# A change to a kernel

A Trainium2 kernel in raw Bass for eight cores. Each change is traced through the code before it is run; then its result is given, and at the end why.

## The inputs

From the reference program:

~~~python
kernel_name = 'mk_adj_seq_d4_adj_r2_3fea8d'
~~~

The reference program's inputs, by name, type and shape, before any split over the cores:

~~~text
x: float32 [8, 1024, 256]
adj: int32 [8, 1024, 1024]
L0_gnn_ln1_g: float32 [256]
L0_gnn_ln1_b: float32 [256]
L0_gnn_ln2_g: float32 [256]
L0_gnn_ln2_b: float32 [256]
L0_gnn_wq: float32 [256, 256]
L0_gnn_bq: float32 [256]
L0_gnn_wk: float32 [256, 256]
L0_gnn_bk: float32 [256]
L0_gnn_wv: float32 [256, 256]
L0_gnn_bv: float32 [256]
L0_gnn_wo: float32 [256, 256]
L0_gnn_bo: float32 [256]
L0_gnn_w1: float32 [256, 1024]
L0_gnn_b1: float32 [1024]
L0_gnn_w2: float32 [1024, 256]
L0_gnn_b2: float32 [256]
L1_gnn_W: float32 [512, 256]
L1_gnn_b: float32 [256]
L1_gnn_gamma: float32 [256]
L1_gnn_beta: float32 [256]
L2_gnn_Wq: float32 [256, 256]
L2_gnn_Wk: float32 [256, 256]
L2_gnn_Wv: float32 [256, 256]
L2_gnn_Wo: float32 [256, 256]
L2_gnn_bo: float32 [256]
L2_gnn_gamma: float32 [256]
L2_gnn_beta: float32 [256]
L3_gnn_Wq: float32 [2, 128, 256]
L3_gnn_bq: float32 [2, 128]
L3_gnn_Wk: float32 [2, 128, 256]
L3_gnn_bk: float32 [2, 128]
L3_gnn_Wc: float32 [2, 256, 256]
L3_gnn_ln_g: float32 [2, 256]
L3_gnn_ln_b: float32 [2, 256]
~~~

## The kernel

This version passes the check below. Parts that the changes do not touch are left out, as marked.

~~~python
import concourse.bass as bass
from concourse import mybir
from contextlib import ExitStack
F32 = mybir.dt.float32
F32R = mybir.dt.float32r
I32 = mybir.dt.int32
ALU = mybir.AluOpType
ACT = mybir.ActivationFunctionType
P = 128
D = 256
DC = D // P
BIG = 1.0e30
# ... lines 13 to 15 left out
class Preload:
    def __init__(self, nc, ctx, N, w1, w2, w_fold, w_dir, gamma, beta, b1, b2):
# ... lines 18 to 23 left out
        self.count = 16 * (3 + len(w_fold) + len(self.rows))
        self.col = ctx.enter_context(nc.sbuf_tensor("mlp_col", [P, 2, DC], F32))
        self.b1_col = ctx.enter_context(nc.sbuf_tensor("mlp_b1_col", [P, b1.shape[0] // P], F32))
        self.b2_row = ctx.enter_context(nc.sbuf_tensor("mlp_b2_row", [P, D], F32))
# ... lines 28 to 43 left out
class FirstNorm:
    def __init__(self, nc, ctx, x, z, tiles):
        def sb(name, shape):
            return ctx.enter_context(nc.sbuf_tensor(f"first_{name}", shape, F32))
        self.x, self.z, self.tiles = x, z, tiles
        self.stats, self.mean_var, self.c = sb("stats", [P, tiles, 6]), sb("mean_var", [P, tiles, 2]), sb("c", [P, 4, tiles])
        self.stats_part, self.stats_done, self.c_part, self.c_done, self.z_done = (
            nc.alloc_semaphore(name=f"first_{n}") for n in ("stats_part", "stats_done", "c_part", "c_done", "z_done"))
# ... lines 52 to 71 left out
class AttentionWeights:
    def __init__(self, nc, ctx, tag, wq, wk, wv, wo, bq, bk, bo, gamma, beta, score_scale, preload=None):
        def sb(name, shape, dt=F32):
            return ctx.enter_context(nc.sbuf_tensor(f"{tag}_{name}", shape, dt))
# ... lines 76 to 89 left out
        self.w_in, self.w_ps, self.w_part = (nc.alloc_semaphore(name=f"{tag}_{n}") for n in ("w_in", "w_ps", "w_part"))
# ... lines 91 to 131 left out
def attention_layers(nc, consts, x_in, x_other, out, stored, mask, xT, qT, v, weights, N):
    T = N // P
    HALF = 512
# ... lines 135 to 149 left out
    with nc.cleanup_on_exit(), ExitStack() as ctx:
        def sb(name, shape, dt=F32):
            return ctx.enter_context(nc.sbuf_tensor(f"att_{name}", shape, dt))
        def pb(name, shape):
            return ctx.enter_context(nc.psum_tensor(f"att_{name}", shape, F32))
        def sem(name):
            return nc.alloc_semaphore(name=f"att_{name}")
# ... lines 157 to 170 left out
        ln_c = [sb(f"ln_c{j}", [P, 4]) for j in range(2)]
        ps_s = [pb(f"ps_s{j}", [P, N]) for j in range(2)]
        ps_t = pb("ps_t", [P, N])
        ps_o = pb("ps_o", [P, HALF])
# ... lines 175 to 239 left out
        def _(act):
# ... lines 241 to 267 left out
            def normalise(g):
                l, t = divmod(g, T)
                act.wait_ge(rstd_done, g + 1)
                act.activation(xs[(l + 1) % 2][:, t, :], y[g % 2][:], ACT.Identity, bias=ln_c[g % 2][:, 2:3],
                               scale=ln_c[g % 2][:, 1:2]).then_inc(normed, 1)
# ... lines 273 to 285 left out
        def _(pe):
            def three(out, l_hi, l_lo, r_hi, r_lo, n, last):
                pe.matmul(out, l_hi, r_hi, start=(n == 0), stop=False)
                pe.matmul(out, l_hi, r_lo, start=False, stop=False)
                return pe.matmul(out, l_lo, r_hi, start=False, stop=(n == last))
# ... lines 291 to 338 left out
            def turn(g):
                if g % T == 0:
                    pe.wait_ge(proj_lo, base[g // T + 1])
                pe.wait_ge(shifted, g + 1)
                for h in range(2):
                    if g > 0:
                        pe.wait_ge(exp_done, 2 * (g - 1) + h + 1)
                    for k in range(h * T // 2, (h + 1) * T // 2):
                        mm = pe.transpose(ps_t[:, k * P:(k + 1) * P], score[g % 2][:, k * P:(k + 1) * P], ident[:])
                    mm.then_inc(turned, 1)
# ... lines 349 to 378 left out
        def _(dve):
# ... lines 380 to 442 left out
            def norm_last(l):
# ... lines 444 to 451 left out
                dve.wait_ge(rstd_part, 3 * g + 2)
                dve.scalar_tensor_tensor(new, row[:], ln_c[g % 2][:, 1:2], w.beta_row[:], ALU.mult, ALU.add).then_inc(last_done, 1)
# ... lines 454 to 486 left out
def direction_layer(nc, tag, consts, nextT, nextQ, nextV, following, x_tok, x_new, adj, mask, adjT, w_parts, bias, gamma, beta, N):
# ... lines 488 to 491 left out
    HALF = 512
    NEXT = TURNED_BEFORE // 2
    with nc.cleanup_on_exit(), ExitStack() as ctx:
        def sb(name, shape, dt=F32):
            return ctx.enter_context(nc.sbuf_tensor(f"{tag}_{name}", shape, dt))
        def pb(name, shape):
            return ctx.enter_context(nc.psum_tensor(f"{tag}_{name}", shape, F32))
        def sem(name):
            return nc.alloc_semaphore(name=f"{tag}_{name}")
# ... lines 501 to 512 left out
        stats, mean_var, ln_c = sb("stats", [P, 6]), sb("mean_var", [P, 2]), sb("ln_c", [P, 4])
        ring = [pb(f"ring{i}", [P, HALF]) for i in range(RING)]
        ps_o = [pb(f"ps_o{i}", [P, 2, HALF]) for i in range(2)]
        names = ("rows_in kind_const_made ones_made proj_full proj_hi proj_lo kind1_made kind2_part kind2_made out_full out_read "
                 "fin_part stats_done rstd_part rstd_done normed new_part new_done mask_made")
        (rows_in, kind_const_made, ones_made, proj_full, proj_hi, proj_lo, kind1_made, kind2_part, kind2_made, out_full, out_read,
         fin_part, stats_done, rstd_part, rstd_done, normed, new_part, new_done, mask_made) = (sem(n) for n in names.split())
        adj_in = [sem(f"adj_in{j}") for j in range(2)]
        mask_in = sem("mask_in")
# ... lines 522 to 549 left out
        def _(pool):
            pool.wait_ge(rows_in, 16 * 3)
            for t in range(T):
                pool.wait_ge(stats_done, t + 1)
                pool.tensor_tensor(ln_c[:, 0:1], mean_var[:, 1:2], small[:, 2:3], ALU.add).then_inc(rstd_part, 1)
                pool.wait_ge(rstd_part, 3 * t + 1)
                pool.tensor_tensor(ln_c[:, 1:2], ln_c[:, 0:1], small[:, 0:1], ALU.pow).then_inc(rstd_part, 1)
                pool.wait_ge(rstd_part, 3 * t + 2)
                pool.tensor_tensor(ln_c[:, 3:4], mean_var[:, 0:1], ln_c[:, 1:2], ALU.mult).then_inc(rstd_part, 1)
                pool.wait_ge(rstd_part, 3 * t + 3)
                pool.tensor_tensor(ln_c[:, 2:3], ln_c[:, 3:4], small[:, 1:2], ALU.mult).then_inc(rstd_done, 1)
                if t < T - 1:
                    pool.wait_ge(normed, t + 1)
                    pool.tensor_tensor(x_new[:, t, :], x_new[:, t, :], gamma_row[:], ALU.mult).then_inc(new_part, 1)
                    pool.wait_ge(new_part, t + 1)
                    pool.tensor_tensor(x_new[:, t, :], x_new[:, t, :], beta_row[:], ALU.add).then_inc(new_done, 1)
        @block.scalar
        def _(act):
            def high(n):
                ps, hi, _ = parts_of(n)
                act.wait_ge(proj_full, n + 1)
                act.activation(hi, ps, ACT.Identity).then_inc(proj_hi, 1)
            def make_kind2(t):
# ... lines 573 to 576 left out
                if t >= 2:
                    act.wait_ge(out_full, t - 1)
                act.activation(kind2[j][:], off[j][:], ACT.Relu, bias=kind_const[:, 1:2], scale=-1.0).then_inc(kind2_made, 1)
            def normalise(t):
                act.wait_ge(rstd_done, t + 1)
                act.activation(x_new[:, t, :], y[:], ACT.Identity, bias=ln_c[:, 2:3], scale=ln_c[:, 1:2]).then_inc(normed, 1)
# ... lines 583 to 596 left out
        def _(pe):
            def three(out, l_hi, l_lo, r_hi, r_lo, n, last):
                pe.matmul(out, l_hi, r_hi, start=(n == 0), stop=False)
                pe.matmul(out, l_hi, r_lo, start=False, stop=False)
                return pe.matmul(out, l_lo, r_hi, start=False, stop=(n == last))
            def turn(n, src, i):
                for c in range(DC):
                    for j in range(2):
                        mm = pe.transpose(ring[n % RING][:, (2 * c + j) * P:(2 * c + j + 1) * P],
                                          src[:, 2 * i + j, c * P:(c + 1) * P], ident[:])
                mm.then_inc(proj_full, 1)
# ... lines 608 to 626 left out
            def aggregate(t):
# ... lines 628 to 639 left out
                mm.then_inc(out_full, 1)
# ... lines 641 to 662 left out
        def _(dve):
# ... lines 664 to 668 left out
            def low(n):
                ps, hi, lo = parts_of(n)
                dve.wait_ge(proj_hi, n + 1)
                dve.tensor_tensor(lo, ps, hi.bitcast(F32), ALU.subtract).then_inc(proj_lo, 1)
            def make_kind1(t):
                j = t % 2
                dve.wait_ge(adj_in[j], 16 * (t // 2 + 1))
                if t >= 2:
                    dve.wait_ge(out_full, t - 1)
                dve.tensor_scalar(kind1[j][:], adj_sb[j][:], 1.0, None, ALU.is_equal).then_inc(kind1_made, 1)
            def finish(t):
                j = t % 2
                dve.wait_ge(out_full, t + 1)
                dve.tensor_scalar(cnt[:], ps_o[j][:, :, D:D + 1], TINY, None, ALU.add).then_inc(fin_part, 1)
# ... lines 683 to 685 left out
                dve.scalar_tensor_tensor(mean1[:], ps_o[j][:, 0, 0:D], inv[:, 0, :], bias_row[:], ALU.mult, ALU.add).then_inc(fin_part, 1)
                dve.wait_ge(fin_part, 5 * t + 3)
                dve.scalar_tensor_tensor(mean12[:], ps_o[j][:, 1, 0:D], inv[:, 1, :], mean1[:], ALU.mult, ALU.add).then_inc(fin_part, 1)
# ... lines 689 to 691 left out
                dve.scalar_tensor_tensor(y[:], mean12[:], 0.0, x_tok[:, t, :], ALU.max, ALU.add).then_inc(out_read, 1)
# ... lines 693 to 695 left out
                dve.bn_aggr(mean_var[:], stats[:]).then_inc(stats_done, 1)
            for n in range(NP):
# ... lines 698 to 700 left out
                if n in MASKS_AT:
                    dve.wait_ge(mask_in, 16)
                    make_mask(dve, mask, EARLY_MASKS + MASKS_AT.index(n)).then_inc(mask_made, 1)
# ... lines 704 to 711 left out
            dve.wait_ge(stats_done, T)
            dve.scalar_tensor_tensor(y[:], y[:], mean_var[:, 0:1], gamma_row[:], ALU.subtract, ALU.mult).then_inc(fin_part, 1)
            low(NP + NEXT - 1)
            dve.wait_ge(fin_part, 5 * T + 1)
            dve.wait_ge(rstd_part, 3 * T - 1)
            dve.scalar_tensor_tensor(x_new[:, T - 1, :], y[:], ln_c[:, 1:2], beta_row[:], ALU.mult, ALU.add).then_inc(new_done, 1)
# ... lines 718 to 726 left out
class HeadsBias:
    def __init__(self, nc, ctx, tag, adj, N):
        def sb(name, shape, dt=F32):
            return ctx.enter_context(nc.sbuf_tensor(f"{tag}_{name}", shape, dt))
# ... lines 731 to 733 left out
        self.bias = [sb(f"bias{j}", [P, N]) for j in range(2)]
        self.adj_in = [nc.alloc_semaphore(name=f"{tag}_adj_in{j}") for j in range(2)]
        self.mask_made, self.edge_made, self.bias_made = (
            nc.alloc_semaphore(name=f"{tag}_{n}") for n in ("mask_made", "edge_made", "bias_made"))
    def load(self, sp, g):
        sp.dma_start(self.bias[g % 2][:].bitcast(I32), self.adj_t[g]).then_inc(self.adj_in[g % 2], 16)
    def make_mask(self, dve, g):
        dve.wait_ge(self.edge_made, 2 * g + 2)
        dve.tensor_scalar(self.bias[g % 2][:], self.bias[g % 2][:].bitcast(I32), 0.0, BIG, ALU.is_le, ALU.mult).then_inc(self.mask_made, 1)
# ... lines 743 to 749 left out
    def make_bias(self, pool, g):
        pool.wait_ge(self.mask_made, g + 1)
        pool.tensor_tensor(self.bias[g % 2][:], self.bias[g % 2][:], self.edges[g % 2][:], ALU.subtract).then_inc(self.bias_made, 1)
# ... lines 753 to 756 left out
def heads_project(nc, tag, consts, x_in, x_tok, qT, kT, q_stack, k_stack, qk_in, v, bias, g1, b1, wq, bq, wk, bk, wv, bv, N):
    T = N // P
    HALF = 512
# ... lines 760 to 766 left out
    with nc.cleanup_on_exit(), ExitStack() as ctx:
        def sb(name, shape, dt=F32):
            return ctx.enter_context(nc.sbuf_tensor(f"{tag}_{name}", shape, dt))
        def sem(name):
            return nc.alloc_semaphore(name=f"{tag}_{name}")
# ... lines 772 to 776 left out
        col = sb("col", [P, 4, DC])
# ... lines 778 to 784 left out
        zT_hi, zT_lo = sb("zT_hi", [P, DC, N], F32R), sb("zT_lo", [P, DC, N], F32R)
        stats, mean_var, ln_c = sb("stats", [P, T, 6]), sb("mean_var", [P, T, 2]), sb("ln_c", [P, 4, T])
# ... lines 787 to 790 left out
        (vec_in, bv_in, ready, vec_turned, col_made, gain_made, wide_made, shift_qk, shift_v, by_dim_made, sum_made, ordered, qk_bias_made, v_bias_made,
         w_scaled, w_high, w_split, full, high, low, stat_part, stats_done, rstd_part, rstd_done, z_done_a, z_done_d) = (sem(n) for n in names.split())
        x_loaded = [sem(f"x_loaded{j}") for j in range(XQ)]
        w_in = [sem(f"w_in{i}") for i in range(3)]
# ... lines 795 to 801 left out
        def _(sp):
            for j in range(XQ):
                part = slice(j * T // XQ, (j + 1) * T // XQ)
# ... lines 805 to 812 left out
            for c in range(DC):
                sp.wait_ge(low, AT["K", c, 1] + 1)
                stack_chunk(sp, k_stack, kT, K_PARTS, qk_in[c], c, slice(0, N))
                sp.wait_ge(low, max(AT["K", c, 1], AT["Q", c, 0]) + 1)
                stack_chunk(sp, q_stack, qT, Q_PARTS, qk_in[c], c, slice(0, EARLY_TILES * P))
        @block.gpsimd
        def _(pool):
            pool.memset(ident[:], 0.0).then_inc(ready, 1)
            for k, value in enumerate((-0.5, -1.0, EPS)):
# ... lines 822 to 825 left out
            for j in range(2):
                half = slice(j * HT, (j + 1) * HT)
                e = [small[:, k:k + 1].to_broadcast([P, HT]) for k in range(3)]
                pool.wait_ge(stats_done, (j + 1) * HT)
                pool.tensor_tensor(ln_c[:, 0, half], mean_var[:, half, 1], e[2], ALU.add).then_inc(rstd_part, 1)
                pool.wait_ge(rstd_part, 3 * j + 1)
                pool.tensor_tensor(ln_c[:, 1, half], ln_c[:, 0, half], e[0], ALU.pow).then_inc(rstd_part, 1)
                pool.wait_ge(rstd_part, 3 * j + 2)
                pool.tensor_tensor(ln_c[:, 3, half], mean_var[:, half, 0], ln_c[:, 1, half], ALU.mult).then_inc(rstd_part, 1)
                pool.wait_ge(rstd_part, 3 * j + 3)
                pool.tensor_tensor(ln_c[:, 2, half], ln_c[:, 3, half], e[1], ALU.mult).then_inc(rstd_done, 1)
            bias.make_bias(pool, 0)
        @block.scalar
        def _(act):
            for i, vector in enumerate((g1, b1, bq, bk)):
                act.dma_start(vec_rows[:, i, :], vector.rearrange("(c p) -> c p", p=P)).then_inc(vec_in, 16)
            def normalise(j):
                act.wait_ge(rstd_done, j + 1)
                for t in range(j * HT, j * HT + HT // 2):
                    act.activation(z[:, t, :], x_tok[:, t, :], ACT.Identity, bias=ln_c[:, 2, t:t + 1],
                                   scale=ln_c[:, 1, t:t + 1]).then_inc(z_done_a, 1)
            normalise(0)
            for n, tile in enumerate(SEQ):
# ... lines 849 to 853 left out
                if tile[0] == "X":
                    ts = slice(2 * tile[1] * P, (2 * tile[1] + 2) * P)
                    act.activation(zT_hi[:, :, ts], ring[n % RING][:].rearrange("p (c n) -> p c n", c=DC), ACT.Identity).then_inc(high, 1)
                else:
# ... lines 858 to 860 left out
                    s = slice(k * HALF, (k + 1) * HALF)
                    act.activation((qT, kT)[kind == "K"][0][:, m, s], ring[n % RING][:], ACT.Identity,
# ... lines 863 to 867 left out
        def _(pe):
            def three(out, l_hi, l_lo, r_hi, r_lo, n, last):
                pe.matmul(out, l_hi, r_hi, start=(n == 0), stop=False)
                pe.matmul(out, l_hi, r_lo, start=False, stop=False)
                return pe.matmul(out, l_lo, r_hi, start=False, stop=(n == last))
            def shift_columns(i):
                pe.wait_ge(col_made, 1)
                pe.wait_ge(w_in[i], 16)
                for m in range(DC):
                    for c in range(DC):
                        mm = pe.matmul(ps_c[:, 8 + i * DC + m:9 + i * DC + m],
                                       w_raw[i][:, c, m * P:(m + 1) * P], col[:, 1, c:c + 1], start=(c == 0), stop=(c == DC - 1))
# ... lines 880 to 884 left out
            def keep_busy(count):
                for i in range(count):
# ... lines 887 to 894 left out
            for n, tile in enumerate(SEQ):
# ... lines 896 to 899 left out
                if kind == "X":
                    pe.wait_ge((z_done_a, z_done_d)[tile[1] % 2], HT // 2 * (tile[1] // 2 + 1))
# ... lines 902 to 905 left out
                elif kind == "V":
# ... lines 907 to 913 left out
                    for r in range(2):
                        t = 2 * tile[1] + r
                        ts = slice(t * P, (t + 1) * P)
                        for c in range(DC):
                            mm = three(ps[:, r * D:(r + 1) * D], zT_hi[:, c, ts], zT_lo[:, c, ts], w_hi[2][:, c, :],
                                       w_lo[2][:, c, :], c, DC - 1)
                else:
# ... lines 921 to 927 left out
                    ws, ts = slice(m * P, (m + 1) * P), slice(k * HALF, (k + 1) * HALF)
                    for c in range(DC):
                        mm = three(ps[:], w_hi[which][:, c, ws], w_lo[which][:, c, ws], zT_hi[:, c, ts], zT_lo[:, c, ts], c, DC - 1)
# ... lines 931 to 939 left out
        def _(dve):
            def statistics(j):
                tiles = range(j * HT, (j + 1) * HT)
                for t in tiles:
                    if t * XQ % T == 0:
                        dve.wait_ge(x_loaded[t * XQ // T], 16)
                    dve.bn_stats(stats[:, t, :], x_tok[:, t, :]).then_inc(stat_part, 1)
                dve.wait_ge(stat_part, (j + 1) * HT)
                for t in tiles:
                    dve.bn_aggr(mean_var[:, t, :], stats[:, t, :]).then_inc(stats_done, 1)
            def normalise(j):
                dve.wait_ge(rstd_done, j + 1)
                for t in range(j * HT + HT // 2, (j + 1) * HT):
                    dve.tensor_scalar(z[:, t, :], x_tok[:, t, :], ln_c[:, 1, t:t + 1], ln_c[:, 2, t:t + 1], ALU.mult, ALU.add)\
                       .then_inc(z_done_d, 1)
            def high_weights(i):
                dve.wait_ge(w_in[i], 16)
                for c in range(DC):
                    dve.tensor_scalar(w_gain[i][:, c, :], w_raw[i][:, c, :], q_gain[:, c:c + 1] if i == 0 else col[:, 0, c:c + 1],
                                      None, ALU.mult).then_inc(w_scaled, 1)
                dve.wait_ge(w_scaled, DC * (1, 0, 2)[i] + DC)
                dve.tensor_copy(by_head(w_hi[i], i), in_heads(w_gain[i])).then_inc(w_high, 1)
            def low_weights(i):
                dve.wait_ge(w_high, (1, 0, 2)[i] + 1)
                dve.tensor_tensor(by_head(w_lo[i], i), in_heads(w_gain[i]), by_head(w_hi[i], i).bitcast(F32), ALU.subtract).then_inc(w_split, 1)
            def sum_columns(i):
                dve.wait_ge(shift_qk, 2 - i)
                dve.tensor_tensor(qk_sum[:, i, :], ps_c[:, 8 + i * DC:8 + (i + 1) * DC], col[:, 2 + i, :], ALU.add).then_inc(sum_made, 1)
            def bias_columns(i):
                dve.wait_ge(ordered, 2 - i)
                dve.tensor_scalar(qk_bias[:, i, :], ps_c[:, 16 + i * DC:16 + (i + 1) * DC], (SCALE, 1.0)[i], None, ALU.mult).then_inc(qk_bias_made, 1)
# ... lines 971 to 974 left out
            dve.tensor_copy(col[:], ps_c[:, 0:4 * DC].rearrange("p (i c) -> p i c", i=4)).then_inc(col_made, 1)
# ... lines 976 to 980 left out
            dve.tensor_scalar(q_gain[:], col[:, 0, :], SCALE, None, ALU.mult).then_inc(gain_made, 1)
            for n, tile in enumerate(SEQ):
# ... lines 983 to 993 left out
                if tile == ("K", 1, 1):
                    low_weights(2)
                    bias_columns(0)
                    for c in range(DC):
                        dve.tensor_copy(shift_wide[:, c, :], col[:, 1, c:c + 1].to_broadcast([P, P])).then_inc(wide_made, 1)
                if tile == ("V", 0):
                    dve.wait_ge(bv_in, 16)
                    dve.wait_ge(shift_v, 1)
                    dve.tensor_tensor(v_bias[:], ps_c[:, D:2 * D], bv_row[:], ALU.add).then_inc(v_bias_made, 1)
# ... lines 1003 to 1007 left out
                if tile[0] == "X":
                    ts = slice(2 * tile[1] * P, (2 * tile[1] + 2) * P)
                    dve.tensor_tensor(zT_lo[:, :, ts], ring[n % RING][:].rearrange("p (c n) -> p c n", c=DC),
                                      zT_hi[:, :, ts].bitcast(F32), ALU.subtract).then_inc(low, 1)
                elif tile[0] == "V":
                    k = tile[1]
                    dve.tensor_tensor(v[:, 2 * k:2 * k + 2, :, :], ring[n % RING][:].rearrange("p (t h d) -> p t h d", t=2, h=H),
                                      v_bias[:].rearrange("p (h d) -> p h d", h=H).unsqueeze(1).to_broadcast([P, 2, H, HD]),
                                      ALU.add).then_inc(low, 1)
                else:
                    kind, m, k = tile
                    s = slice(k * HALF, (k + 1) * HALF)
# ... lines 1020 to 1022 left out
                    dve.scalar_tensor_tensor(lo[:, m, s], ring[n % RING][:], qk_bias[:, int(kind == "K"), m:m + 1],
                                             hi[:, m, s].bitcast(F32), ALU.add, ALU.subtract).then_inc(low, 1)
                if tile == ("Q", 1, 0):
                    bias.make_mask(dve, 0)
def heads_attend(nc, tag, consts, x_res, x_new, qT, kT, q_stack, k_stack, qk_in, v, bias, preload, first_norm, wo, bo, N):
    T = N // P
    HALF = 512
    NG = H // GROUP
    STEPS = T * H
    LAST = STEPS - 1
    with nc.cleanup_on_exit(), ExitStack() as ctx:
        def sb(name, shape, dt=F32):
            return ctx.enter_context(nc.sbuf_tensor(f"{tag}_{name}", shape, dt))
        def pb(name, shape):
            return ctx.enter_context(nc.psum_tensor(f"{tag}_{name}", shape, F32))
        def sem(name):
            return nc.alloc_semaphore(name=f"{tag}_{name}")
# ... lines 1040 to 1051 left out
        ps_t = [pb(f"ps_t{i}", [P, HALF]) for i in range(3)]
        ps_o = pb("ps_o", [P, 2, NG, P])
        TURN_ATT = [H - 1] * (T - 1) + [H - 2]
        slots = []
        for n in range(STEPS):
            g, h = divmod(n, H)
            slots += [("turn", n, 0), ("turn", n, 1)]
            slots += [("raw", g - 1)] * (g > 0 and h == 5) + [("out", g - 2)] * (g > 1 and h == 1) + [("att", g - 1)] * (g > 0 and h == TURN_ATT[g])
        slots += [("out", T - 2), ("raw", T - 1), ("att", T - 1), ("out", T - 1)]
        slot_at = {use: i for i, use in enumerate(slots)}
        def bank(*use):
            return ps_t[slot_at[use] % len(ps_t)]
        names = ("w_in w_part w_split score_full taken exp_done turned evac_a evac_d "
                 "group_out raw_done raw_turned inv_done att_done attT_full attT_high attT_low wo_full x_done res_ready")
        (w_in, w_part, w_split, score_full, taken, exp_done, turned, evac_a, evac_d,
         group_out, raw_done, raw_turned, inv_done, att_done, attT_full, attT_high, attT_low, wo_full, x_done, res_ready) = (sem(n) for n in names.split())
        block = ctx.enter_context(nc.Block())
        @block.sync
        def _(sp):
            for c in range(DC):
                stack_chunk(sp, q_stack, qT, Q_PARTS, qk_in[DC], c, slice(EARLY_TILES * P, N))
# ... lines 1073 to 1081 left out
        def _(pool):
            bias.make_bias(pool, 1)
            pool.wait_ge(w_in, 16 * 2)
            pool.tensor_tensor(x_res[:], x_res[:], bo_row[:].unsqueeze(1).to_broadcast([P, T, D]), ALU.add).then_inc(res_ready, 1)
# ... lines 1086 to 1088 left out
            pool.tensor_tensor(wo_lo[:], wo_raw[:], wo_hi[:].bitcast(F32), ALU.subtract).then_inc(w_split, 1)
# ... lines 1090 to 1093 left out
        def _(act):
            def exps(n):
# ... lines 1096 to 1099 left out
                act.activation(prob[n % 2][:], score[n % 3][:], ACT.Exp, bias=row_min[n % 3][:], scale=-1.0,
                               accum_out=sums[g % 3][:, h:h + 1]).then_inc(exp_done, 1)
            def evacuate(n):
                act.wait_ge(turned, 2 * n + 1)
                act.activation(probT[n // GROUP % 2][:, n % GROUP, 0:T // 2, :],
                               bank("turn", n, 0)[:].rearrange("p (t n) -> p t n", n=P), ACT.Copy).then_inc(evac_a, 1)
            def raw_out(g):
                act.wait_ge(group_out, g + 1)
                act.activation(outT[:], ps_o[:, g % 2, :, :], ACT.Copy).then_inc(raw_done, 1)
            def att_high(g):
                act.wait_ge(attT_full, g + 1)
                act.activation(attT_hi[:], bank("att", g)[:, 0:D].rearrange("p (c n) -> p c n", c=DC), ACT.Identity)\
# ... lines 1112 to 1131 left out
        def _(pe):
            def three(out, l_hi, l_lo, r_hi, r_lo, n, last):
                pe.matmul(out, l_hi, r_hi, start=(n == 0), stop=False)
                pe.matmul(out, l_hi, r_lo, start=False, stop=False)
                return pe.matmul(out, l_lo, r_hi, start=False, stop=(n == last))
            def scores(n):
# ... lines 1138 to 1144 left out
                for k in range(2):
                    mm = pe.matmul(ps_s[n % 2][:, k * HALF:(k + 1) * HALF], q_stack[:, h, g * P:(g + 1) * P],
                                   k_stack[:, h, k * HALF:(k + 1) * HALF], start=True, stop=True)
                mm.then_inc(score_full, 1)
            def wait_free(*use):
# ... lines 1150 to 1152 left out
                last = slots[i - len(ps_t)]
                if last[0] == "turn":
                    pe.wait_ge((evac_a, evac_d)[last[2]], last[1] + 1)
                elif last[0] == "raw":
                    pe.wait_ge(att_done, last[1] + 1)
                elif last[0] == "att":
                    pe.wait_ge(attT_low, last[1] + 1)
                else:
                    pe.wait_ge(x_done, last[1] + 1)
            def turn(n):
                pe.wait_ge(exp_done, n + 1)
                for k in range(2):
                    wait_free("turn", n, k)
                    for c in range(T // 2):
                        at = k * HALF + c * P
                        mm = pe.transpose(bank("turn", n, k)[:, c * P:(c + 1) * P], prob[n % 2][:, at:at + P], ident[:])
                    mm.then_inc(turned, 1)
            def weigh(m):
# ... lines 1171 to 1175 left out
                for c in range(T):
                    for r in range(GROUP):
                        mm = pe.matmul(ps_o[HD * r:HD * r + HD, g % 2, hg, :], v[:, c, hg * GROUP + r, :],
# ... lines 1179 to 1194 left out
            def project(g):
                pe.wait_ge(attT_low, g + 1)
                wait_free("out", g)
                for c in range(DC):
                    mm = three(bank("out", g)[:, 0:D], attT_hi[:, c, :], attT_lo[:, c, :], wo_hi[:, c, :], wo_lo[:, c, :], c, DC - 1)
# ... lines 1200 to 1202 left out
            for n in range(STEPS):
# ... lines 1204 to 1206 left out
                turn(n)
# ... lines 1208 to 1223 left out
        def _(dve):
            def take(n):
# ... lines 1226 to 1231 left out
                dve.tensor_tensor_reduce(score[n % 3][:], ps_s[n % 2][:], bias.bias[g % 2][:], 1.0, 3.0e38, ALU.add, ALU.min,
                                         row_min[n % 3][:]).then_inc(taken, 1)
            def evacuate(n):
                dve.wait_ge(turned, 2 * n + 2)
                dve.tensor_copy(probT[n // GROUP % 2][:, n % GROUP, T // 2:T, :],
                                bank("turn", n, 1)[:].rearrange("p (t n) -> p t n", n=P)).then_inc(evac_d, 1)
            def average(g):
# ... lines 1239 to 1242 left out
                dve.tensor_tensor(att[:], bank("raw", g)[:, 0:D].rearrange("p (h d) -> p h d", h=H),
                                  inv[:].to_broadcast([P, H, HD]), ALU.mult).then_inc(att_done, 1)
            def att_low(g):
                dve.wait_ge(attT_high, g + 1)
                dve.tensor_tensor(attT_lo[:], bank("att", g)[:, 0:D].rearrange("p (c n) -> p c n", c=DC),
                                  attT_hi[:].bitcast(F32), ALU.subtract).then_inc(attT_low, 1)
            def add_residual(g):
                dve.wait_ge(wo_full, g + 1)
                dve.wait_ge(res_ready, 1)
                dve.tensor_tensor(x_new[:, g, :], bank("out", g)[:, 0:D], x_res[:, g, :], ALU.add).then_inc(x_done, 1)
            take(0)
            take(1)
            for n in range(STEPS):
                g, h = divmod(n, H)
                if n + 2 < STEPS:
                    take(n + 2)
                if g > 1 and h == 0:
                    att_low(g - 2)
                if n == LAST:
                    att_low(T - 2)
                evacuate(n)
                if g > 0 and h == 5:
                    average(g - 1)
                if g > 1 and h == 1:
                    add_residual(g - 2)
                if h == 2 and g < T - 1:
                    bias.make_mask(dve, g + 1)
                if g == T - 2 and h >= H // 2 and h - H // 2 < first_norm.tiles:
                    dve.wait_ge(x_done, h - H // 2 + 1)
                    first_norm.statistics(dve, h - H // 2)
                if g == T - 1 and h == 0:
                    first_norm.aggregate(dve)
            add_residual(T - 2)
            average(T - 1)
            att_low(T - 1)
            add_residual(T - 1)
FW = 4 * D
FT = FW // P
def mlp_layer(nc, tag, consts, x_tok, x_out, preload, following, w_dir_parts, adj, N):
    HALF = 512
    CT = HALF // P
    NC = N // HALF
    with nc.cleanup_on_exit(), ExitStack() as ctx:
        def sb(name, shape, dt=F32):
            return ctx.enter_context(nc.sbuf_tensor(f"{tag}_{name}", shape, dt))
        def pb(name, shape):
            return ctx.enter_context(nc.psum_tensor(f"{tag}_{name}", shape, F32))
        def sem(name):
            return nc.alloc_semaphore(name=f"{tag}_{name}")
        ident, small = consts
        w1_raw, w2_raw, col, b1_col, b2_row = preload.w1, preload.w2, preload.col, preload.b1_col, preload.b2_row
        w1_hi, w1_lo = sb("w1_hi", [P, DC, FW], F32R), sb("w1_lo", [P, DC, FW], F32R)
        w2_hi, w2_lo = sb("w2_hi", [P, FT, D], F32R), sb("w2_lo", [P, FT, D], F32R)
# ... lines 1296 to 1321 stand in the diff
        def _(pool):
            half, minus, eps = (small[:, k:k + 1].to_broadcast([P, CT]) for k in range(3))
            def norm_consts(c):
                pool.wait_ge(stats_done, c * CT)
                pool.tensor_tensor(ln_c[:, 0, :], mean_var[:, :, 1], eps, ALU.add).then_inc(rstd_part, 1)
                pool.wait_ge(rstd_part, 3 * c - 2)
                pool.tensor_tensor(ln_c[:, 1, :], ln_c[:, 0, :], half, ALU.pow).then_inc(rstd_part, 1)
                pool.wait_ge(rstd_part, 3 * c - 1)
                pool.tensor_tensor(ln_c[:, 3, :], mean_var[:, :, 0], ln_c[:, 1, :], ALU.mult).then_inc(rstd_part, 1)
                pool.wait_ge(rstd_part, 3 * c)
# ... lines 1332 to 1338 stand in the diff
            for c in range(1, NC):
                norm_consts(c)
                residual(c)
        @block.scalar
        def _(act):
# ... lines 1344 to 1356 stand in the diff
                    act.wait_ge(h_full, n + 1)
                    if n >= 2:
                        act.wait_ge(h_low, n - 1)
# ... lines 1360 to 1372 stand in the diff
                pe.matmul(out, l_hi, r_hi, start=(n == 0), stop=False)
                pe.matmul(out, l_hi, r_lo, start=False, stop=False)
                return pe.matmul(out, l_lo, r_hi, start=False, stop=(n == last))
# ... lines 1376 to 1382 stand in the diff
                    mm.then_inc(z_full, 1)
            turn(0)
            following.tensor(pe, ps_f)
            for c in range(NC):
                pe.wait_ge(zT_low, DC * (c + 1))
                for f in range(FT):
                    n = FT * c + f
                    if c == 0 and f * P % (FW // 2) == 0:
                        pe.wait_ge(w1_split, f * P // (FW // 2) + 1)
                    if n >= 2:
# ... lines 1393 to 1405 stand in the diff
                    s = slice(t * P, (t + 1) * P)
# ... lines 1407 to 1413 stand in the diff
            def split_low(c):
                for d in range(DC):
                    n = DC * c + d
                    dve.wait_ge(zT_high, n + 1)
                    if c > 0:
                        dve.wait_ge(zT_low, n - DC + 1)
# ... lines 1420 to 1426 stand in the diff
                   .then_inc(w1_split, 1)
            dve.wait_ge(preload.loaded, preload.count)
# ... lines 1429 to 1443 stand in the diff
                    n = FT * c + f
                    if f % 2:
# ... lines 1446 to 1458 stand in the diff
                        following.vector(dve, 0, ps_f)
                    if c == 0 and t == 2:
                        following.vector(dve, 1)
                    if c == 0 and t == 3:
                        following.vector(dve, 2)
                    if last and t == 0:
                        dve.tensor_copy(w_dir_parts[0][:], preload.w_dir).then_inc(w_part, 1)
                    if last and t == 1:
                        dve.wait_ge(w_part, 1)
                        dve.tensor_tensor(w_dir_parts[1][:], preload.w_dir, w_dir_parts[0][:].bitcast(F32), ALU.subtract).then_inc(w_part, 1)
                    if last and 2 * t < EARLY_MASKS:
                        dve.wait_ge(mask_in[t], 16)
                        for m in (2 * t, 2 * t + 1):
                            make_mask(dve, preload.mask, m).then_inc(mask_made, 1)
def graph_net(nc, x, adj, adj_turned, ln1_g, ln1_b, ln2_g, ln2_b, wq0, bq0, wk0, bk0, wv0, bv0, wo0, bo0, w1, b1, w2, b2,
              w_dir, b_dir, gamma1, beta1, wq2, wk2, wv2, wo2, bo2, gamma2, beta2, wq3, bq3, wk3, bk3, wc3, gamma3, beta3,
              out):
    B, N, _ = x.shape
    out_stored = nc.alloc_semaphore(name="out_stored")
    T = N // P
    L, _, F = wq3.shape
    with ExitStack() as tokens:
        x_a, x_b = (tokens.enter_context(nc.sbuf_tensor(f"x_{n}", [P, T, D], F32)) for n in "ab")
        consts = [tokens.enter_context(nc.sbuf_tensor(n, [P, w], F32)) for n, w in (("ident", P), ("small", 3))]
        preload = Preload(nc, tokens, N, w1, w2, (wq2, wk2, wv2, wo2), w_dir, ln2_g, ln2_b, b1, b2)
        with ExitStack() as heads:
            qT, kT = (preload.parts(i, N) for i in range(2))
            q_stack = heads.enter_context(nc.sbuf_tensor("q_stack", [PARTS * HD, H, N], F32R))
            k_stack = heads.enter_context(nc.sbuf_tensor("k_stack", [PARTS * HD, H, N], F32R))
            v = heads.enter_context(nc.sbuf_tensor("v_heads", [P, T, H, HD], F32))
            qk_in = [nc.alloc_semaphore(name=f"qk_in{c}") for c in range(DC + 1)]
            bias = HeadsBias(nc, heads, "bias", adj, N)
            first_norm = FirstNorm(nc, heads, x_b, x_a, T // 2)
            heads_project(nc, "proj", consts, x, x_a, qT, kT, q_stack, k_stack, qk_in, v, bias, ln1_g, ln1_b, wq0, bq0, wk0, bk0, wv0, bv0, N)
            heads_attend(nc, "heads", consts, x_a, x_b, qT, kT, q_stack, k_stack, qk_in, v, bias, preload, first_norm, wo0, bo0, N)
        fold = AttentionWeights(nc, tokens, "fold_w", wq2, wk2, wv2, wo2, None, None, bo2, gamma2, beta2, float(D) ** -0.5, preload)
        w_dir_parts = [tokens.enter_context(nc.sbuf_tensor(f"w_dir_{part}", [P, 2, DC, D], F32R)) for part in ("hi", "lo")]
        mlp_layer(nc, "mlp", consts, x_b, x_a, preload, fold, w_dir_parts, adj, N)
        xT, qT = ([tokens.enter_context(nc.sbuf_tensor(f"{n}T_{part}", [P, DC, N], F32R)) for part in ("hi", "lo")] for n in "xq")
        v = [tokens.enter_context(nc.sbuf_tensor(f"v_{part}", [P, T, DV], F32R)) for part in ("hi", "lo")]
        direction_layer(nc, "dir", consts, xT, qT, v, fold, x_a, x_b, adj, preload.mask, adj_turned, w_dir_parts, b_dir, gamma1, beta1, N)
        last = [AttentionWeights(nc, tokens, f"att{k}_w", wq3[k], wk3[k], wc3[k], None, bq3[k], bk3[k], None, gamma3[k],
                                 beta3[k], float(F) ** -0.5) for k in range(L)]
        attention_layers(nc, consts, x_b, x_a, out, out_stored, preload.mask, xT, qT, v, [fold] + last, N)
# ... lines 1503 to 1513 left out
def kernel(**inputs):
# ... lines 1515 to 1518 left out
    B, N, _ = adj.shape
# ... lines 1520 to 1532 left out
~~~

## The check

Each version is built for the chip and then run in the instruction-level simulator with its race detector on. The run must end, and the outputs must be finite and agree with the reference within bounds. A version can fail by a data race, a semaphore race, a deadlock, NaN or inf, wrong values, a read of memory that it has not written, or a refusal by the build. The simulator fills memory that was never written with NaN and refuses most reads of bytes that still belong to an earlier tile.

## Change 1, to the kernel above

~~~diff
--- before.py
+++ after.py
@@ -1296,26 +1296,27 @@
         x_c, x_new = ([x[:, c * CT:(c + 1) * CT, :] for c in range(NC)] for x in (x_tok, x_out))
         z = sb("z", [P, CT, D])
         zT = sb("zT", [P, DC, HALF])
-        zT_hi, zT_lo = sb("zT_hi", [P, DC, HALF], F32R), sb("zT_lo", [P, DC, HALF], F32R)
+        zT_hi, zT_lo = sb("zT_hi", [P, NC, DC, HALF], F32R), sb("zT_lo", [P, NC, DC, HALF], F32R)
         h = [sb(f"h{i}", [P, HALF]) for i in range(2)]
-        h_hi, h_lo = sb("h_hi", [P, FT, HALF], F32R), sb("h_lo", [P, FT, HALF], F32R)
+        h_hi, h_lo = sb("h_hi", [P, NC * FT, HALF], F32R), sb("h_lo", [P, NC * FT, HALF], F32R)
         stats, mean_var, ln_c = sb("stats", [P, CT, 6]), sb("mean_var", [P, CT, 2]), sb("ln_c", [P, 4, CT])
         ps_z = pb("ps_z", [P, DC, HALF])
         ps_h = [pb(f"ps_h{i}", [P, HALF]) for i in range(2)]
         ps_o = [pb(f"ps_o{i}", [P, HALF]) for i in range(2)]
         ps_f = [pb(f"ps_f{i}", [P, HALF]) for i in range(2)]
+        w2_half = [slice(k * FT // 2, (k + 1) * FT // 2) for k in range(2)]
         w1_half = [slice(k * FW // 2, (k + 1) * FW // 2) for k in range(2)]
         names = ("w_part w1_high w1_split w2_high w2_split z_full zT_made zT_high zT_low h_full h_gelu h_high_a h_high_d h_low "
-                 "stat_part stats_done rstd_part rstd_done z_done res_done out_full x_done mask_made")
+                 "stat_part stats_done rstd_part rstd_done z_done_a z_done_d res_done out_full x_done mask_made")
         (w_part, w1_high, w1_split, w2_high, w2_split, z_full, zT_made, zT_high, zT_low, h_full, h_gelu, h_high_a, h_high_d, h_low,
-         stat_part, stats_done, rstd_part, rstd_done, z_done, res_done, out_full, x_done, mask_made) = (sem(n) for n in names.split())
+         stat_part, stats_done, rstd_part, rstd_done, z_done_a, z_done_d, res_done, out_full, x_done, mask_made) = (sem(n) for n in names.split())
         mask_in = [sem(f"mask_in{i}") for i in range(EARLY_MASKS // 2)]
         adj_t = adj[0].rearrange("(t p) m -> p t m", p=P)
         block = ctx.enter_context(nc.Block())
         @block.sync
         def _(sp):
             following.sync(sp)
-            for i, (split, count) in enumerate(((w1_split, 2), (w2_split, 1), (following.w_ps, 2))):
+            for i, (split, count) in enumerate(((w1_split, 2), (w2_split, 2), (following.w_ps, 2))):
                 sp.wait_ge(split, count)
                 sp.dma_start(preload.mask[:, 2 * i:2 * i + 2, :].bitcast(I32), adj_t[:, 2 * i:2 * i + 2, :]).then_inc(mask_in[i], 16)
         @block.gpsimd
@@ -1332,7 +1333,8 @@
                 pool.tensor_tensor(ln_c[:, 2, :], ln_c[:, 3, :], minus, ALU.mult).then_inc(rstd_done, 1)
             def residual(c):
                 if c > 0:
-                    pool.wait_ge(z_done, CT * c)
+                    pool.wait_ge(z_done_a, CT // 2 * c)
+                    pool.wait_ge(z_done_d, CT // 2 * c)
                 pool.tensor_tensor(x_c[c], x_c[c], b2_row[:].unsqueeze(1).to_broadcast([P, CT, D]), ALU.add).then_inc(res_done, 1)
             pool.wait_ge(h_low, 1)
             residual(0)
@@ -1344,13 +1346,12 @@
             def split_high(c):
                 for d in range(DC):
                     act.wait_ge(z_full, DC * c + d + 1)
-                    act.activation(zT_hi[:, d, :], ps_z[:, d, :], ACT.Identity, bias=col[:, 1, d:d + 1],
+                    act.activation(zT_hi[:, c, d, :], ps_z[:, d, :], ACT.Identity, bias=col[:, 1, d:d + 1],
                                    scale=col[:, 0, d:d + 1]).then_inc(zT_high, 1)
             act.wait_ge(preload.loaded, preload.count)
             act.activation(w1_hi[:, :, w1_half[0]], w1_raw[:, :, w1_half[0]], ACT.Identity).then_inc(w1_high, 1)
             split_high(0)
             act.activation(w1_hi[:, :, w1_half[1]], w1_raw[:, :, w1_half[1]], ACT.Identity).then_inc(w1_high, 1)
-            act.activation(w2_hi[:], w2_raw, ACT.Identity).then_inc(w2_high, 1)
             for c in range(NC):
                 for f in range(FT):
                     n = FT * c + f
@@ -1360,13 +1361,17 @@
                     act.activation(h[f % 2][:], ps_h[f % 2][:], ACT.Gelu, bias=b1_col[:, f:f + 1]).then_inc(h_gelu, 1)
                     if f % 2:
                         act.wait_ge(h_gelu, n + 1)
-                        act.activation(h_hi[:, f, :], h[f % 2][:], ACT.Identity).then_inc(h_high_a, 1)
-                if c + 1 < NC:
-                    act.wait_ge(rstd_done, c + 1)
-                    for t in range(CT):
-                        act.activation(z[:, t, :], x_c[c + 1][:, t, :], ACT.Identity, bias=ln_c[:, 2, t:t + 1],
-                                       scale=ln_c[:, 1, t:t + 1]).then_inc(z_done, 1)
-                    split_high(c + 1)
+                        act.activation(h_hi[:, n, :], h[f % 2][:], ACT.Identity).then_inc(h_high_a, 1)
+                    if c + 1 < NC and f == 3:
+                        act.wait_ge(rstd_done, c + 1)
+                        for t in range(CT // 2):
+                            act.activation(z[:, t, :], x_c[c + 1][:, t, :], ACT.Identity, bias=ln_c[:, 2, t:t + 1],
+                                           scale=ln_c[:, 1, t:t + 1]).then_inc(z_done_a, 1)
+                    if c + 1 < NC and f == 6:
+                        split_high(c + 1)
+                    if c == NC - 1 and f in (1, 3):
+                        k = f // 2
+                        act.activation(w2_hi[:, w2_half[k], :], w2_raw[:, w2_half[k], :], ACT.Identity).then_inc(w2_high, 1)
         @block.tensor
         def _(pe):
             def three(out, l_hi, l_lo, r_hi, r_lo, n, last):
@@ -1376,7 +1381,9 @@
             def turn(c):
                 src = z if c else x_new[0]
                 if c > 0:
-                    pe.wait_ge(z_done, CT * c)
+                    pe.wait_ge(z_done_a, CT // 2 * c)
+                    pe.wait_ge(z_done_d, CT // 2 * c)
+                    pe.wait_ge(zT_low, DC * c)
                 for d in range(DC):
                     for t in range(CT):
                         mm = pe.transpose(ps_z[:, d, t * P:(t + 1) * P], src[:, t, d * P:(d + 1) * P], ident[:])
@@ -1393,13 +1400,13 @@
                         pe.wait_ge(h_gelu, n - 1)
                     s = slice(f * P, (f + 1) * P)
                     for d in range(DC):
-                        mm = three(ps_h[f % 2][:], w1_hi[:, d, s], w1_lo[:, d, s], zT_hi[:, d, :], zT_lo[:, d, :], d, DC - 1)
+                        mm = three(ps_h[f % 2][:], w1_hi[:, d, s], w1_lo[:, d, s], zT_hi[:, c, d, :], zT_lo[:, c, d, :], d, DC - 1)
                     mm.then_inc(h_full, 1)
-                if c == 0:
-                    pe.wait_ge(w2_split, 1)
+                    if f == 5 and c + 1 < NC:
+                        turn(c + 1)
+            pe.wait_ge(w2_split, 2)
+            for c in range(NC):
                 for t in range(CT):
-                    if t == 1 and c + 1 < NC:
-                        turn(c + 1)
                     n = CT * c + t
                     if n >= 2:
                         pe.wait_ge(x_done, n - 1)
@@ -1407,7 +1414,7 @@
                     for f in range(FT):
                         if t == 0:
                             pe.wait_ge(h_low, FT * c + f + 1)
-                        mm = three(ps_o[t % 2][:, 0:D], h_hi[:, f, s], h_lo[:, f, s], w2_hi[:, f, :], w2_lo[:, f, :], f, FT - 1)
+                        mm = three(ps_o[t % 2][:, 0:D], h_hi[:, FT * c + f, s], h_lo[:, FT * c + f, s], w2_hi[:, f, :], w2_lo[:, f, :], f, FT - 1)
                     mm.then_inc(out_full, 1)
         @block.vector
         def _(dve):
@@ -1420,7 +1427,7 @@
                     dve.tensor_scalar(zT[:, d, :], ps_z[:, d, :], col[:, 0, d:d + 1], col[:, 1, d:d + 1], ALU.mult, ALU.add)\
                        .then_inc(zT_made, 1)
                     dve.wait_ge(zT_made, n + 1)
-                    dve.tensor_tensor(zT_lo[:, d, :], zT[:, d, :], zT_hi[:, d, :].bitcast(F32), ALU.subtract).then_inc(zT_low, 1)
+                    dve.tensor_tensor(zT_lo[:, c, d, :], zT[:, d, :], zT_hi[:, c, d, :].bitcast(F32), ALU.subtract).then_inc(zT_low, 1)
             def low_w1(k):
                 dve.wait_ge(w1_high, k + 1)
                 dve.tensor_tensor(w1_lo[:, :, w1_half[k]], w1_raw[:, :, w1_half[k]], w1_hi[:, :, w1_half[k]].bitcast(F32), ALU.subtract)\
@@ -1429,15 +1436,13 @@
             low_w1(0)
             split_low(0)
             low_w1(1)
-            dve.wait_ge(w2_high, 1)
-            dve.tensor_tensor(w2_lo[:], w2_raw, w2_hi[:].bitcast(F32), ALU.subtract).then_inc(w2_split, 1)
             for c in range(NC):
                 last = c == NC - 1
                 for f in range(FT):
-                    if not last and f in (2, 3):
-                        for t in range((f - 2) * CT // 2, (f - 1) * CT // 2):
+                    if not last and f in (1, 2):
+                        for t in range((f - 1) * CT // 2, f * CT // 2):
                             dve.bn_stats(stats[:, t, :], x_c[c + 1][:, t, :]).then_inc(stat_part, 1)
-                    if not last and f == 4:
+                    if not last and f == 2:
                         dve.wait_ge(stat_part, (c + 1) * CT)
                         for t in range(CT):
                             dve.bn_aggr(mean_var[:, t, :], stats[:, t, :]).then_inc(stats_done, 1)
@@ -1446,13 +1451,25 @@
                         dve.wait_ge(h_high_a, n // 2 + 1)
                     else:
                         dve.wait_ge(h_gelu, n + 1)
-                        dve.tensor_copy(h_hi[:, f, :], h[f % 2][:]).then_inc(h_high_d, 1)
+                        dve.tensor_copy(h_hi[:, n, :], h[f % 2][:]).then_inc(h_high_d, 1)
                         dve.wait_ge(h_high_d, n // 2 + 1)
-                    dve.tensor_tensor(h_lo[:, f, :], h[f % 2][:], h_hi[:, f, :].bitcast(F32), ALU.subtract).then_inc(h_low, 1)
+                    dve.tensor_tensor(h_lo[:, n, :], h[f % 2][:], h_hi[:, n, :].bitcast(F32), ALU.subtract).then_inc(h_low, 1)
+                    if not last and f == 4:
+                        dve.wait_ge(rstd_done, c + 1)
+                        for t in range(CT // 2, CT):
+                            dve.tensor_scalar(z[:, t, :], x_c[c + 1][:, t, :], ln_c[:, 1, t:t + 1], ln_c[:, 2, t:t + 1], ALU.mult, ALU.add)\
+                               .then_inc(z_done_d, 1)
+                    if not last and f == 6:
+                        split_low(c + 1)
+                    if last and f in (2, 4):
+                        k = f // 2 - 1
+                        dve.wait_ge(w2_high, k + 1)
+                        dve.tensor_tensor(w2_lo[:, w2_half[k], :], w2_raw[:, w2_half[k], :], w2_hi[:, w2_half[k], :].bitcast(F32), ALU.subtract)\
+                           .then_inc(w2_split, 1)
+            for c in range(NC):
+                last = c == NC - 1
                 dve.wait_ge(res_done, c + 1)
                 for t in range(CT):
-                    if t == 1 and not last:
-                        split_low(c + 1)
                     dve.wait_ge(out_full, CT * c + t + 1)
                     dve.tensor_tensor(x_new[c][:, t, :], ps_o[t % 2][:, 0:D], x_c[c][:, t, :], ALU.add).then_inc(x_done, 1)
                     if c == 0 and t == 1:
~~~

### Trace

1. The hunks, in diff order.
- Allocations: `zT_hi`/`zT_lo` gain an `NC` axis; `h_hi`/`h_lo` become `[P, NC * FT, HALF]`; `w2_half` is new; `z_done` becomes `z_done_a` and `z_done_d`.
- Sync: the `w2_split` count is now 2.
- Pool: `residual` waits on both z semaphores, at `CT // 2 * c`.
- Act: `zT_hi[:, c, d, :]`, `h_hi[:, n, :]`; half of z after f == 3, `split_high` after f == 6, `w2_hi` in halves in the last chunk.
- PE: `turn` gets three waits and runs after f == 5; the up-projection of all chunks comes before the down-projection.
- DVE: statistics move to f 1 and 2, half of z to f == 4, `split_low` to f == 6, `w2_lo` halves to f 2 and 4; the output loop is separate.

2. Sizes. `scores` covers a row of `ps_s` with two HALF pieces, so N = 1024, T = 8, NC = 2, CT = 4, DC = 2, FT = 8. Growth per partition: `zT_hi`/`zT_lo` from 8 to 16 KiB together, `h_hi`/`h_lo` from 32 to 64 KiB, so +40 KiB. This layer now holds w1 parts 16, w2 parts 16, z 4, zT 4, zT parts 16, h 4 and h parts 64, about 124 KiB. Outside it are `x_a`/`x_b` 16, `ident` 0.5 and `w_dir_parts` 8. The mask is 32 KiB, and the sync waits on `w1_split`, `w2_split` and `following.w_ps` before its DMAs suggest it overlays the raw weights. That gives roughly 182 KiB plus small rows and the `fold` tensors, whose allocation is left out. The Trainium skill's SBUF page gives about 208 KiB usable, leaving some 25 KiB for `fold`. The total cannot be formed exactly; nothing printed shows an overflow. PSUM is unchanged: 2 + 2 + 2 + 2 banks.

3. Does the mask DMA overwrite `w2_raw` too early? If it overlays, both halves must be read first. ACT reads half k and raises `w2_high`; DVE waits `w2_high >= k + 1`, reads the half and raises `w2_split`. Count 2 means both ACT and both DVE reads are complete. `sp.wait_ge(split, count)` with 2 closes it. Halves are rows 0:4 and 4:8: k = f // 2 gives 0, 1 on ACT; f // 2 - 1 gives 0, 1 on DVE.

4. Statistics for chunk 1. At f = 1, `range(0, 2)`; at f = 2, `range(2, 4)`; then `stat_part >= 4` and four `bn_aggr`, so `stats_done` = 4. Pool's `norm_consts(1)` waits exactly 4, then `rstd_part` 1, 2, 3, and leaves `rstd_done` = 1. ACT and DVE wait `rstd_done >= c + 1` = 1 at c = 0. Pool enters this after `h_low >= 1` and `residual(0)`, which touches only `x_c[0]`. DVE's f = 0 work supplies that `h_low`, so the chain has no loop back.

5. Can ACT's pause at f == 3 stall DVE before the statistics are out? DVE's `bn_aggr` sits at the top of its f = 2 trip. DVE needs `h_gelu >= 1` at f = 0 and `h_high_a >= 1` at f = 1, both issued by ACT before its pause. DVE f = 3 needs `h_high_a >= 2`, also issued before the z block. No cycle.

6. z itself. ACT writes tiles 0, 1 (`z_done_a` = 2); DVE writes tiles 2, 3 with two pointer scalars `ln_c[:, 1]`, `ln_c[:, 2]`, mult then add, matching ACT's scale and bias (`z_done_d` = 2). All operands are F32 SBUF starting at partition 0, so the instruction is legal for DVE. Does `residual(1)` change `x_c[1]` while either still reads it? Pool waits for 2 on both, so all four reads have completed, and `bn_stats` reads precede them through `stats_done`.

7. `turn(1)` after PE's f = 5. It needs `z_done_a >= 2`, `z_done_d >= 2`, `zT_low >= 2`. DVE posts z after its f = 4 trip, which needs `h_gelu >= 5`, hence `h_full >= 5`, already produced. ACT's f = 4 needs `h_low >= 3`, from DVE f = 2. So PE advances. Are the two `ps_z` banks free? `zT_low` = 2 follows both chunk 0 zT instructions on DVE, and each waited `zT_high`, raised by ACT's read. The new `zT_low` wait closes both readers.

8. Splits of chunk 1. ACT after f = 6 waits `z_full` 3 and 4; PE raised them before f = 6's matmuls. It writes `zT_hi[:, 1, d, :]`. DVE after f = 6 waits `zT_high` 3, 4, `zT_low` 1, 2 and `zT_made` 3, 4. ACT on d = 1 beside DVE on d = 0 are separate banks, as [P, 512] F32 fills one. Meanwhile PE f = 6 and 7 read `zT_hi[:, 0]`, a different slot, which is why the axis was needed. PE c = 1 waits `zT_low >= 4`; DVE reaches that without needing f = 7.

9. Hidden activations over the long count. n runs 0..15; `h[f % 2]` is reused under `h_low >= n - 1`, and `ps_h` under `h_gelu >= n - 1`. At n = 9 DVE waits `h_high_a >= 5`: four from chunk 0 plus this one. At n = 11 ACT's f = 3 needs `h_low >= 10`, from DVE f = 1. DVE's f = 2 wait for `w2_high` 1 depends on ACT f = 1, and f = 4's wait for 2 on ACT f = 3, neither of which waits for DVE's later work. `h_hi[:, n]` has sixteen distinct slots, so chunk 1 never overwrites chunk 0 before the delayed down-projection.

10. Down-projection. PE waits `w2_split >= 2`, then at t = 0 `h_low >= FT * c + f + 1`; each `h_lo` waited for its `h_hi`, so both are complete. For n = 2, `x_done >= 1` frees `ps_o[0]`; for n = 7, `x_done >= 6` frees `ps_o[1]`. DVE waits `res_done` 1, then 2. Does writing `x_new[0]` hit `turn(0)`'s source? `out_full` comes long after those transposes, and matmuls complete in order. `x_new[1]` is separate from z.

11. `following.vector` now runs later, still at c == 0, t 1 to 3; `following.tensor` is issued on PE before all of this, so PE cannot be waiting for it there. Its body is left out. The first mask reads wait `mask_in[0..2]`; DVE has already posted both `w2_split` increments, so the DMAs can proceed. `last` is redefined in the second loop and no old `z_done` remains.

12. The riskiest access is PE's rewrite of `ps_z` in the middle of the up-projection, closed by `pe.wait_ge(zT_low, DC * c)`. Every wait count traced is reachable and every reuse is covered. The remaining doubt is the 40 KiB growth beside left-out allocations. The forecast is a pass.

Verdict before the run: it passes the check (chance of passing: 85 in 100).

### Result

The version passed the check. It also gave the right result on a Trainium2 chip.

## Why change 1 passed

A near version failed with a data race:

~~~text
RaceCondition: Single-core race (core 0)
WRITE(mlp_zT_hi) without proper synchronization with prior op READ(mlp_zT_hi) which is PE instruction #1465, but this WRITE is only synchronized with PE instructions through #1462.
Prior Instruction I-3183 :  PE Matmult out=[dt.float32@mlp_ps_h1_set:[[512, 128], [1, 512]]] in=[dt.float32r@mlp_zT_hi_set:[[1024, 128], [1, 512]], dt.float32r@mlp_w1_lo_set+896:[[2048, 128], [1, 128]]] start_tensor_calc=False stop_tensor_calc=False tile_size=(128, 128) tile_position=(0, 0) 
[cut]
~~~

From that version to this one:

~~~diff
--- before.py
+++ after.py
@@ -1297,5 +1297,5 @@
         z = sb("z", [P, CT, D])
         zT = sb("zT", [P, DC, HALF])
-        zT_hi, zT_lo = sb("zT_hi", [P, DC, HALF], F32R), sb("zT_lo", [P, DC, HALF], F32R)
+        zT_hi, zT_lo = sb("zT_hi", [P, NC, DC, HALF], F32R), sb("zT_lo", [P, NC, DC, HALF], F32R)
         h = [sb(f"h{i}", [P, HALF]) for i in range(2)]
         h_hi, h_lo = sb("h_hi", [P, NC * FT, HALF], F32R), sb("h_lo", [P, NC * FT, HALF], F32R)
@@ -1347,5 +1347,5 @@
                 for d in range(DC):
                     act.wait_ge(z_full, DC * c + d + 1)
-                    act.activation(zT_hi[:, d, :], ps_z[:, d, :], ACT.Identity, bias=col[:, 1, d:d + 1],
+                    act.activation(zT_hi[:, c, d, :], ps_z[:, d, :], ACT.Identity, bias=col[:, 1, d:d + 1],
                                    scale=col[:, 0, d:d + 1]).then_inc(zT_high, 1)
             act.wait_ge(preload.loaded, preload.count)
@@ -1401,5 +1401,5 @@
                     s = slice(f * P, (f + 1) * P)
                     for d in range(DC):
-                        mm = three(ps_h[f % 2][:], w1_hi[:, d, s], w1_lo[:, d, s], zT_hi[:, d, :], zT_lo[:, d, :], d, DC - 1)
+                        mm = three(ps_h[f % 2][:], w1_hi[:, d, s], w1_lo[:, d, s], zT_hi[:, c, d, :], zT_lo[:, c, d, :], d, DC - 1)
                     mm.then_inc(h_full, 1)
                     if f == 5 and c + 1 < NC:
@@ -1428,5 +1428,5 @@
                        .then_inc(zT_made, 1)
                     dve.wait_ge(zT_made, n + 1)
-                    dve.tensor_tensor(zT_lo[:, d, :], zT[:, d, :], zT_hi[:, d, :].bitcast(F32), ALU.subtract).then_inc(zT_low, 1)
+                    dve.tensor_tensor(zT_lo[:, c, d, :], zT[:, d, :], zT_hi[:, c, d, :].bitcast(F32), ALU.subtract).then_inc(zT_low, 1)
             def low_w1(k):
                 dve.wait_ge(w1_high, k + 1)
~~~

The easiest place to break is `split_high(c + 1)`, issued on ACT after f == 6 while PE still has f = 7 of chunk 0 to run. By then ACT has passed `act.wait_ge(h_full, n + 1)` with 7, so the matmuls of f = 0 to 6 are complete, but those of f = 7 are not ordered. `zT_hi[:, c, d, :]` keeps it right: chunk 1 goes to its own slot, and PE reads `zT_hi[:, c, d, :]` with c = 0.

The near version had one slot per d. Its message fits. The prior reader writes `mlp_ps_h1`, so f is odd, and `mlp_w1_lo_set+896` is 7 × 128, so f = 7, d = 0, the last matmul of `three`. PE was known complete only through #1462, likely the last matmul of f = 6. The writer's line is cut; it is likely the d = 0 write of `split_high(1)`.

The rule, from the message, is that an engine's write to bytes that another engine read earlier must be synchronized with every such read. In the passing kernel before the change, one slot sufficed because `split_high(c + 1)` came after the whole f loop, behind `h_full` 8. The one-slot `zT_lo` write probably had the same gap; no run shows it.

The trace in hindsight. The forecast was right. Step 8 decided it, by the separate `zT_hi` slot.

Step 8, "PE f = 6 and 7 read": ACT has waited `h_full` 7, so only f = 7 overlaps.

Step 7, "The new zT_low wait closes both readers", and step 12's riskiest access: PE already passed `pe.wait_ge(zT_low, DC * (c + 1))` with 2 before chunk 0's matmuls, so the new wait for 2 adds nothing. The near run shows the riskiest access was `zT_hi`.

Step 2, "roughly 182 KiB": 124 + 16 + 0.5 + 8 + 32 = 180.5.

Steps 2 and 3 guessed the mask's overlay; steps 2 and 11 rested on left-out bodies. The pass settles that the space fits. Step 11, "so the DMAs can proceed": both `w2_split` increments are not enough for the third mask DMA, which also waits for `following.w_ps` at 2, and the lines that raise it are left out.

To carry over. When the next chunk's operand write is moved into the loop that still reads the current chunk, compare the last matmul that the writer's wait covers with the last one that reads the buffer; any remainder needs a second slot or a further wait.
